# A change to a kernel

A Trainium2 kernel in raw Bass. Each change is traced through the code before it is run; then its result is given, and at the end why.

## The inputs

From the reference program:

~~~python
kernel_name = 'mk_prb_d1_jaxref_r8_41c45a'
~~~

The reference program's inputs, by name, type and shape:

~~~text
L0_attn_x: float32 [32, 256, 128]
L0_attn_Wq: float32 [128, 128]
L0_attn_bq: float32 [128]
L0_attn_Wk: float32 [128, 128]
L0_attn_bk: float32 [128]
L0_attn_Wv: float32 [128, 128]
L0_attn_bv: float32 [128]
L0_attn_Wo: float32 [128, 128]
L0_attn_bo: float32 [128]
L0_ffn_weight: float32 [128, 128]
L0_ffn_bias: float32 [128]
~~~

## The kernel

This version passes the check below.

~~~python
LOG={}
from contextlib import ExitStack
import concourse.bass as bass
from concourse import mybir
ALU = mybir.AluOpType
ACT = mybir.ActivationFunctionType
AX = mybir.AxisListType
F32 = mybir.dt.float32
F16 = mybir.dt.float16
BF16 = mybir.dt.bfloat16
I32 = mybir.dt.int32
P = 128
BATCH, SEQ, HEADS = 32, 256, 16
HEAD = P // HEADS
TILES = BATCH * SEQ // P
QUADS = HEADS // 4
SCALE = HEAD ** -0.5
EPS = 1e-5
FP8_MAX = 448.0
MAGIC = 1.5 * 2.0 ** 20
TINY = 2.0 ** -6
EXPONENT = 0x7F800000
LEAD = 5
UNROLL = 4
ROUNDS = BATCH // UNROLL
GROUP = 8
GROUPS = TILES // GROUP
GROUP_BUFS = 4
T_ID, T_COS, T_SIN, T_FLAG = 0, P, P + SEQ, P + 2 * SEQ
T_COLS = T_FLAG + 1
EVEN = {1: ("out", -2), 2: ("q", 4), 3: ("q_swapped", 4), 4: ("turn_maxima", 1), 5: ("turn_values", -1),
        6: ("k", 4), 7: ("turn_heads", -1)}
ODD = {0: ("k_swapped", 3), 1: ("out", -2), 2: ("v", 1), 4: ("turn_maxima", 1), 5: ("turn_values", -1),
       7: ("turn_heads", -1)}
LATER_GROUPS = {(-4, 0): 1, (-4, 1): 2, (-4, 2): 3, (-4, 3): 4, (-4, 4): 5, (-4, 6): 6, (-3, 0): 7}
def plan_side_jobs():
    at = {}
    for n in range(-4, BATCH + 2):
        for s in range(8):
            name, ahead = (ODD if n % 2 else EVEN).get(s, (None, 0))
            if name and 0 <= n + ahead < BATCH:
                at[name, n + ahead] = len(at)
    return at
def attention_and_ffn(nc, tables, x, wq, bq, wk, bk, wv, bv, wo, bo, wf, bf, out):
    side_at = plan_side_jobs()
    per_round = len(EVEN) * 2 + len(ODD) * 2
    def exists(it, k):
        return not isinstance(it, int) or 0 <= UNROLL * it + k < BATCH
    def batch(it, k):
        return it * UNROLL + k
    def lead_in(it):
        return isinstance(it, int) and it < 0
    def later_group(it, k, s):
        return LATER_GROUPS.get((UNROLL * it + k, s)) if lead_in(it) else None
    def side(name, it, k):
        if isinstance(it, int):
            return side_at.get((name, UNROLL * it + k), -1) + 1
        first = side_at[name, UNROLL + k]
        for r in range(1, ROUNDS - 1):
            assert side_at[name, UNROLL * r + k] == first + per_round * (r - 1)
        return it * per_round + (first - per_round + 1)
    def until(engine, semaphore, value):
        import inspect
        LOG.setdefault(inspect.currentframe().f_back.f_lineno if inspect.currentframe().f_back.f_code.co_name!='until_dma' else inspect.currentframe().f_back.f_back.f_lineno,[]).append(value if isinstance(value,int) else None)
        if not isinstance(value, int) or value > 0:
            engine.wait_ge(semaphore, value)
    def pass_wait(engine, semaphore):
        engine.sem_inc(semaphore, 1)
    def rounds(engine, body):
        body(-1)
        body(0)
        with engine.Fori(1, ROUNDS - 1) as it:
            body(it)
        body(ROUNDS - 1)
    with ExitStack() as ctx:
        def sbuf(name, shape, dt):
            return ctx.enter_context(nc.sbuf_tensor(name, shape, dt))
        def psum(name, shape, dt):
            return ctx.enter_context(nc.psum_tensor(name, shape, dt))
        def sem(name):
            return ctx.enter_context(nc.semaphore(name))
        scratch = [[nc.dram_tensor(f"scratch_{n}{r}", [P, 4, 2 * SEQ], F16, kind="Internal").ap()
                    for r in range(2)] for n in "qk"]
        table = sbuf("table", [P, T_COLS], F32)
        ident = table[:, T_ID:T_ID + P]
        cos, sin = table[:, T_COS:T_COS + SEQ], table[:, T_SIN:T_SIN + SEQ]
        ident16 = sbuf("ident16", [P, P], F16)
        identb = sbuf("identb", [P, P], BF16)
        raw = sbuf("raw", [P, 5, P], F32)
        wo_order = sbuf("wo_order", [P, P], F32)
        wqT = sbuf("wqT", [P, 2, P], F32)
        wkT = sbuf("wkT", [P, 2, P], F32)
        wvT = sbuf("wvT", [P, P], F32)
        woT = sbuf("woT", [P, P], F32)
        w8 = sbuf("w8", [P, P], BF16)
        w8T = sbuf("w8T", [P, P], BF16)
        bias_rows = sbuf("bias_rows", [3, 3, P], F32)
        bias_cols = sbuf("bias_cols", [P, 3, 3], F32)
        bv_wide = sbuf("bv_wide", [P, P], F32)
        bo_rows = sbuf("bo_rows", [P, P], F32)
        bf_rows = sbuf("bf_rows", [P, P], F32)
        small = sbuf("small", [P, 16], F32)
        quant_w = sbuf("quant_w", [P, 4, P], F32)
        fill = sbuf("fill", [P, 2, 2 * SEQ], F16)
        xg = sbuf("xg", [P, GROUP_BUFS, GROUP, P], F32)
        xn = sbuf("xn", [P, 2, GROUP, P], F32)
        stats = sbuf("stats", [P, 2, GROUP, 6], F32)
        moments = sbuf("moments", [P, 2, GROUP, 2], F32)
        spread = sbuf("spread", [P, 2, GROUP], F32)
        root = sbuf("root", [P, 2, GROUP], F32)
        rstd = sbuf("rstd", [P, 2, GROUP], F32)
        newton = sbuf("newton", [P, GROUP], F32)
        largest = sbuf("largest", [P, GROUPS], F32)
        xnT = sbuf("xnT", [P, BATCH * SEQ], F32)
        xc = sbuf("xc", [P, 2, 2 * SEQ], F32)
        turned = sbuf("turned", [P, 2, 2, 2 * SEQ], F32)
        rotated = sbuf("rotated", [P, 2 * SEQ], F32)
        parts = sbuf("parts", [P, 2, 2, 2 * SEQ], F16)
        q_stack = sbuf("q_stack", [P, UNROLL, QUADS, SEQ], F16)
        k_stack = sbuf("k_stack", [P, UNROLL, HEADS, SEQ], F16)
        maxima = sbuf("maxima", [P, 2, 2, HEADS], F16)
        max_rows = sbuf("max_rows", [HEADS, 2, SEQ], F16)
        probs = sbuf("probs", [P, 8, 2 * SEQ], F32)
        v_pad = sbuf("v_pad", [P, UNROLL, 2, HEADS, 32], F32)
        valuesT = sbuf("valuesT", [P, 2 * SEQ], F32)
        inverse = sbuf("inverse", [P, 32], F32)
        heads = sbuf("heads", [P, SEQ], F32)
        headsT = sbuf("headsT", [P, SEQ], F32)
        x8_scaled = sbuf("x8_scaled", [P, SEQ], F32)
        x8_clipped = sbuf("x8_clipped", [P, SEQ], F32)
        x8_magic = sbuf("x8_magic", [P, 2, SEQ], F32)
        x8_sum = sbuf("x8_sum", [P, SEQ], F32)
        x8 = sbuf("x8", [P, 2, SEQ], BF16)
        x_rows = sbuf("x_rows", [P, 2, 2, P], F32)
        x_bias = sbuf("x_bias", [P, 2, P], F32)
        ffn = sbuf("ffn", [P, 2, P], BF16)
        attn = sbuf("attn", [P, 2, P], F32)
        result = sbuf("result", [P, 2, 2, P], F32)
        ps_rows = [psum(f"ps_rows{r}", [P, 4, SEQ], F32) for r in range(2)]
        ps_cols = [psum(f"ps_cols{r}", [P, 2 * SEQ], F32) for r in range(2)]
        ps_values = psum("ps_values", [P, 2 * SEQ], F32)
        ps_side = psum("ps_side", [P, 2 * SEQ], F32)
        ps_side16 = ps_side[:].bitcast(F16)
        ps_sideb = ps_side[:].bitcast(BF16)
        setup_loaded = sem("setup_loaded")
        dve_step = sem("dve_step")
        stacks_cleared = sem("stacks_cleared")
        weight_largest = sem("weight_largest")
        biases_ready = sem("biases_ready")
        bias_cols_ready = sem("bias_cols_ready")
        stats_ready = sem("stats_ready")
        pool_filled = sem("pool_filled")
        biases_turned = sem("biases_turned")
        weights_turned = sem("weights_turned")
        weights_ready = sem("weights_ready")
        fill_stored = sem("fill_stored")
        weight_reduced = sem("weight_reduced")
        weight_quantised = sem("weight_quantised")
        weight8_turned = sem("weight8_turned")
        bias_summed = sem("bias_summed")
        rows_loaded = [sem(f"rows_loaded{r}") for r in range(GROUP_BUFS)]
        variance_ready = sem("variance_ready")
        root_ready = sem("root_ready")
        rstd_ready = sem("rstd_ready")
        normalised = sem("normalised")
        group_largest = sem("group_largest")
        group_turned = sem("group_turned")
        group_copied = sem("group_copied")
        largest_ready = sem("largest_ready")
        largest_reduced = sem("largest_reduced")
        scales_ready = sem("scales_ready")
        sp_passed, pool_passed, dve_passed = sem("sp_passed"), sem("pool_passed"), sem("dve_passed")
        xc_loaded = [sem(f"xc_loaded{r}") for r in range(2)]
        side_written = sem("side_written")
        side_read = sem("side_read")
        pool_rotated = sem("pool_rotated")
        high_cut = sem("high_cut")
        low_cut = sem("low_cut")
        parts_stored = [sem(f"parts_stored{c}") for c in "qk"]
        stack_loaded = [sem(f"stack_loaded{r}") for r in range(UNROLL)]
        shift_loaded = [sem(f"shift_loaded{r}") for r in range(UNROLL)]
        rows_scored = sem("rows_scored")
        rows_reduced = sem("rows_reduced")
        cols_scored = sem("cols_scored")
        probs_ready = sem("probs_ready")
        values_summed = sem("values_summed")
        values_copied = sem("values_copied")
        sums_inverted = sem("sums_inverted")
        x8_scaled_ready = sem("x8_scaled_ready")
        x8_exponent_ready = sem("x8_exponent_ready")
        x8_clipped_ready = sem("x8_clipped_ready")
        x8_magic_ready = sem("x8_magic_ready")
        x8_sum_ready = sem("x8_sum_ready")
        x8_ready = sem("x8_ready")
        x_loaded = [sem(f"x_loaded{r}") for r in range(2)]
        x_bias_ready = sem("x_bias_ready")
        result_ready = sem("result_ready")
        stored = [sem(f"stored{r}") for r in range(2)]
        amax_w, amax_w_all, scale_w, inv_w = (small[:, i:i + 1] for i in range(4))
        amax_x, amax_x_all, scale_x, inv_x = (small[:, i:i + 1] for i in range(4, 8))
        unscale = small[:, 8:9]
        SETUP_LOADS = 11
        def swapped(ap):
            return ap.rearrange("p (i two) -> p i two", two=2)
        block = ctx.enter_context(nc.Block())
        @block.sync
        def _(sp):
            def until_dma(semaphore, value):
                until(sp, semaphore, value)
                if not isinstance(value, int):
                    pass_wait(sp, sp_passed)
            sp.dma_start(table[:], tables).then_inc(setup_loaded, 16)
            for i, w in enumerate((wq, wk, wv, wo, wf)):
                sp.dma_start(raw[:, i, :], w).then_inc(setup_loaded, 16)
            for i, b in enumerate((bq, bk, bv)):
                sp.dma_start(bias_rows[i:i + 1, 0, :], b.rearrange("(one f) -> one f", one=1)).then_inc(setup_loaded, 16)
            sp.dma_start(bo_rows[:], bo.partition_broadcast(P)).then_inc(setup_loaded, 16)
            sp.dma_start(bf_rows[:], bf.partition_broadcast(P)).then_inc(setup_loaded, 16)
            until_dma(pool_filled, 5)
            for c in range(2):
                for r in range(2):
                    sp.dma_start(scratch[c][r][:, 3, :], fill[:, c, :]).then_inc(fill_stored, 16)
            until_dma(fill_stored, 64)
            def load_xc(it, k):
                if exists(it, k):
                    r = (k // 2) % 2
                    until_dma(group_copied, it + k // 4 + 1)
                    until_dma(side_written, side("v", it, k - 4))
                    src = xnT[:, bass.ds(batch(it, k) * SEQ, 2 * SEQ)]
                    sp.dma_start(xc[:, r, :], src).then_inc(xc_loaded[r], 16)
            def store_parts(c, it, k):
                if not exists(it, k):
                    return
                r = (k // 2) % 2
                pair = it * 2 + k // 2
                for b in range(2):
                    until_dma(stack_loaded[(k + b) % UNROLL], (it + (k - 4) // 4 + 1) * 80)
                until_dma(low_cut, pair * 2 + c + 1)
                one, two = (slice(0, 1), slice(1, 3)) if c == 0 else (slice(2, 3), slice(0, 2))
                sp.dma_start(scratch[c][r][:, one, :], parts[:, c, 0:1, :]).then_inc(parts_stored[c], 16)
                sp.dma_start(scratch[c][r][:, two, :], parts[:, c, :, :]).then_inc(parts_stored[c], 16)
            def load_stacks(it, k):
                if not exists(it, k):
                    return
                r, b, buf = (k // 2) % 2, k % 2, k % UNROLL
                pair = it * 2 + k // 2
                cols = slice(b * SEQ, (b + 1) * SEQ)
                until_dma(cols_scored, (batch(it, k) - 3) * HEADS)
                until_dma(parts_stored[0], pair * 32 + 32)
                src = scratch[0][r].rearrange("(t f) c w -> (f c) t w", t=QUADS)
                sp.dma_start(q_stack[:, buf], src[:, :, cols]).then_inc(stack_loaded[buf], 16)
                until_dma(parts_stored[1], pair * 32 + 32)
                src = scratch[1][r].rearrange("(t f) c w -> (f c) t w", t=QUADS)
                until_dma(stacks_cleared, 1)
                for j in range(4):
                    rows = slice(32 * j, 32 * j + 32)
                    sp.dma_start(k_stack[rows, buf, j:HEADS:4, :], src[rows, :, cols])\
                      .then_inc(stack_loaded[buf], 16)
            def load_shift(it, k):
                if not exists(it, k):
                    return
                buf = k % UNROLL
                until_dma(side_read, side("turn_maxima", it, k))
                for t in range(QUADS):
                    sp.dma_start(q_stack[3:P:32, buf, t, :], max_rows[4 * t:4 * t + 4, k % 2, :])\
                      .then_inc(shift_loaded[buf], 16)
            def store_result(it, k):
                if exists(it, k):
                    until_dma(result_ready, batch(it, k) + 1)
                    dst = out[bass.ds(batch(it, k), 1)].rearrange("o (t p) d -> p (o t) d", p=P)
                    sp.dma_start(dst, result[:, k % 2]).then_inc(stored[k % 2], 16)
            def load_x(it, k):
                if exists(it, k):
                    until_dma(x_bias_ready, batch(it, k) - 1)
                    src = x[bass.ds(batch(it, k), 1)].rearrange("o (t p) d -> p (o t) d", p=P)
                    sp.dma_start(x_rows[:, k % 2], src).then_inc(x_loaded[k % 2], 16)
            def body(it):
                for k in range(0, UNROLL, 2):
                    load_xc(it, k + 4)
                    store_result(it, k - 3)
                    load_stacks(it, k + 3)
                    load_shift(it, k + 1)
                    load_x(it, k)
                    store_parts(0, it, k + 4)
                    store_parts(1, it, k + 4)
                    store_result(it, k - 2)
                    load_x(it, k + 1)
                    load_shift(it, k + 2)
                    load_stacks(it, k + 4)
            rounds(sp, body)
            for k in (-3, -2, -1):
                store_result(ROUNDS, k)
            for r in range(2):
                until_dma(stored[r], BATCH // 2 * 16)
        @block.gpsimd
        def _(pool):
            g = nc.gpsimd
            g.memset(k_stack[:, 2:4].bitcast(F32), 0.0).then_inc(pool_filled, 1)
            g.memset(v_pad[:], 0.0).then_inc(pool_filled, 1)
            until(pool, pool_filled, 2)
            quads = v_pad[:].rearrange("p b kt (g e j) c -> p (b kt g) e j c", e=2, j=4)
            for e in range(2):
                g.memset(quads[:, :, e, :, 16 * e + 8], 1.0).then_inc(pool_filled, 1)
            def normalise(group):
                r = group % 2
                until(pool, rstd_ready, group + 1)
                until(pool, group_turned, group - 1)
                until(pool, group_largest, group - 1)
                for i in range(GROUP):
                    ins = g.tensor_scalar(xn[:, r, i, :], xg[:, group % GROUP_BUFS, i, :], moments[:, r, i, 0:1],
                                          rstd[:, r, i:i + 1], ALU.subtract, ALU.mult)
                ins.then_inc(normalised, 1)
            normalise(0)
            until(pool, setup_loaded, 16 * SETUP_LOADS)
            g.memset(fill[:, 0, :], 0.0)
            g.tensor_scalar(fill[:, 1, :], table[:, T_FLAG:T_FLAG + 1].to_broadcast([P, 2 * SEQ]), 1.0, None,
                            ALU.mult).then_inc(pool_filled, 1)
            until(pool, weight_largest, 1)
            g.partition_all_reduce(amax_w_all, amax_w, P, bass.bass_isa.ReduceOp.absmax).then_inc(weight_reduced, 1)
            normalise(1)
            normalise(2)
            def cut(c, it, k):
                if not exists(it, k):
                    return
                done = (it * 2 + k // 2) * 2 + c
                until(pool, side_read, side(("q_swapped", "k_swapped")[c], it, k))
                until(pool, low_cut, done)
                g.tensor_tensor(rotated[:], turned[:, c, 0, :], turned[:, c, 1, :], ALU.add).then_inc(pool_rotated, 1)
                until(pool, pool_rotated, done + 1)
                until(pool, parts_stored[c], (it * 2 + k // 2) * 32)
                pass_wait(pool, pool_passed)
                g.tensor_scalar(parts[:, c, 0, :], rotated[:], 1.0, None, ALU.mult).then_inc(high_cut, 1)
                until(pool, high_cut, done + 1)
                g.tensor_tensor(parts[:, c, 1, :], rotated[:], parts[:, c, 0, :], ALU.subtract).then_inc(low_cut, 1)
            def add_bias(it, k):
                if exists(it, k):
                    until(pool, x_loaded[k % 2], (it * 2 + k // 2 + 1) * 16)
                    until(pool, side_read, side("out", it, k - 1))
                    bias = bo_rows[:].rearrange("p (one d) -> p one d", one=1).to_broadcast([P, 2, P])
                    g.tensor_tensor(x_bias[:], x_rows[:, k % 2], bias, ALU.add).then_inc(x_bias_ready, 1)
            def quantise(it, k):
                if not exists(it, k):
                    return
                n = batch(it, k) + 1
                until(pool, x8_ready, n - 1)
                until(pool, x8_exponent_ready, n)
                pass_wait(pool, pool_passed)
                g.tensor_scalar(x8_magic[:, 1, :], x8_magic[:, 0, :], TINY, MAGIC, ALU.max, ALU.mult)\
                 .then_inc(x8_magic_ready, 1)
                g.tensor_scalar(x8_clipped[:], x8_scaled[:], -FP8_MAX, None, ALU.max).then_inc(x8_clipped_ready, 1)
                until(pool, x8_magic_ready, n)
                until(pool, x8_clipped_ready, n)
                g.tensor_tensor(x8_sum[:], x8_clipped[:], x8_magic[:, 1, :], ALU.add).then_inc(x8_sum_ready, 1)
                until(pool, x8_sum_ready, n)
                until(pool, side_written, side("out", it, k - 2))
                g.tensor_tensor(x8[:, k % 2, :], x8_sum[:], x8_magic[:, 1, :], ALU.subtract).then_inc(x8_ready, 1)
            def finish(it, k):
                if exists(it, k):
                    until(pool, side_read, side("out", it, k))
                    until(pool, stored[k % 2], (it * 2 + k // 2) * 16)
                    g.tensor_tensor(result[:, k % 2], attn[:], ffn[:], ALU.add).then_inc(result_ready, 1)
            def body(it):
                for k in range(UNROLL):
                    if lead_in(it) and k == 1:
                        for group in (3, 4, 5, 6):
                            normalise(group)
                    if lead_in(it) and k == 2:
                        normalise(7)
                        until(pool, largest_ready, 1)
                        g.partition_all_reduce(amax_x_all, amax_x, P, bass.bass_isa.ReduceOp.absmax)\
                         .then_inc(largest_reduced, 1)
                    if k % 2:
                        cut(1, it, k + 3)
                    finish(it, k - 2)
                    add_bias(it, k - 1)
                    if k % 2 == 0:
                        cut(0, it, k + 4)
                    quantise(it, k)
            rounds(pool, body)
            finish(ROUNDS, -2)
            add_bias(ROUNDS, -1)
            finish(ROUNDS, -1)
        @block.scalar
        def _(act):
            x_tiles = x.rearrange("b (t p) d -> (b t) p d", p=P)
            def load_group(group):
                until(act, normalised, group - GROUP_BUFS + 1)
                act.dma_start(xg[:, group % GROUP_BUFS],
                              x_tiles[group * GROUP:(group + 1) * GROUP].rearrange("t p d -> p t d"))\
                   .then_inc(rows_loaded[group % GROUP_BUFS], 16)
            def take_root(group):
                r = group % 2
                until(act, variance_ready, group + 1)
                nc.scalar.activation(root[:, r, :], spread[:, r, :], ACT.Sqrt).then_inc(root_ready, 1)
            def copy_group(group):
                r = group % 2
                until(act, group_turned, group + 1)
                nc.scalar.copy(xnT[:, group * GROUP * P:(group + 1) * GROUP * P],
                               ps_rows[r][:].rearrange("p a b -> p (a b)")).then_inc(group_copied, 1)
            for group in range(GROUP_BUFS):
                load_group(group)
            take_root(0)
            def exponentials(it, k, s):
                if not exists(it, k):
                    return
                for h in (2 * s, 2 * s + 1):
                    done = batch(it, k) * HEADS + h
                    if h % 4 == 0:
                        until(act, values_summed, batch(it, k) * QUADS + h // 4 - 1)
                    until(act, cols_scored, done + 1)
                    nc.scalar.activation(probs[:, h % 8, :], ps_cols[h % 2][:], ACT.Exp, scale=SCALE)\
                      .then_inc(probs_ready, 1)
            def side_job(it, k, s):
                name, ahead = (ODD if k % 2 else EVEN).get(s, (None, 0))
                j = k + ahead
                if name not in ("v", "turn_maxima", "turn_heads") or not exists(it, j):
                    return
                until(act, side_written, side(name, it, j))
                if name == "turn_maxima":
                    until(act, shift_loaded[(j - 2) % UNROLL], (it + (j - 2) // 4 + 1) * 64)
                    ins = nc.scalar.copy(max_rows[:, j % 2, :], ps_side16[0:HEADS, 0:SEQ])
                elif name == "turn_heads":
                    until(act, side_written, side("out", it, j - 1))
                    ins = nc.scalar.copy(headsT[:], ps_side[:, 0:SEQ])
                else:
                    until(act, values_summed, (batch(it, j) - 2) * QUADS)
                    until(act, pool_filled, 5)
                    for b in range(2):
                        src = ps_side[:, b * SEQ:(b + 1) * SEQ].rearrange("p (a e j d) -> p a e j d", e=2, j=4, d=HEAD)
                        dst = v_pad[:, (j + b) % UNROLL].rearrange("p kt (g e j) c -> p (kt g) e j c", e=2, j=4)
                        for e in range(2):
                            ins = nc.scalar.copy(dst[:, :, e, :, 16 * e:16 * e + HEAD], src[:, :, e])
                ins.then_inc(side_read, 1)
            def copy_values(it, k):
                if exists(it, k):
                    until(act, values_summed, batch(it, k) * QUADS + QUADS)
                    until(act, side_written, side("turn_values", it, k - 1))
                    nc.scalar.copy(valuesT[:], ps_values[:]).then_inc(values_copied, 1)
            def act_batch(it, k):
                for s in range(8):
                    if s == 2:
                        copy_values(it, k - 1)
                    exponentials(it, k, s)
                    side_job(it, k, s)
                    if group := later_group(it, k, s):
                        take_root(group)
                        if group >= 2:
                            copy_group(group - 2)
                        if GROUP_BUFS <= group + 2 < GROUPS:
                            load_group(group + 2)
                        if group == GROUPS - 1:
                            copy_group(group - 1)
                            copy_group(group)
            def body(it):
                for k in range(UNROLL):
                    act_batch(it, k)
            rounds(act, body)
            act_batch(ROUNDS, 0)
            act_batch(ROUNDS, 1)
        @block.vector
        def _(dve):
            v = nc.vector
            steps = [0]
            def step(ins):
                steps[0] += 1
                ins.then_inc(dve_step, 1)
                dve.wait_ge(dve_step, steps[0])
            def begin(ins):
                steps[0] += 1
                ins.then_inc(dve_step, 1)
            def scales(amax_all, scale, inverse_scale):
                step(v.tensor_scalar(scale, amax_all, 1e-12, None, ALU.max))
                step(v.reciprocal(inverse_scale, scale))
                step(v.tensor_scalar(scale, inverse_scale, FP8_MAX, FP8_MAX, ALU.mult, ALU.min))
                step(v.reciprocal(inverse_scale, scale))
            def take_stats(group, tiles):
                for i in tiles:
                    v.bn_stats(stats[:, group % 2, i, :], xg[:, group % GROUP_BUFS, i, :]).then_inc(stats_ready, 1)
            def norm_group(group):
                r = group % 2
                def fill_in(*tiles):
                    if group + 1 < GROUPS:
                        if 0 in tiles:
                            until(dve, rows_loaded[(group + 1) % GROUP_BUFS], ((group + 1) // GROUP_BUFS + 1) * 16)
                        take_stats(group + 1, tiles)
                until(dve, normalised, group - 1)
                until(dve, stats_ready, group * GROUP + GROUP)
                for i in range(GROUP):
                    ins = v.bn_aggr(moments[:, r, i, :], stats[:, r, i, :])
                step(ins)
                v.tensor_scalar(spread[:, r, :], moments[:, r, :, 1], EPS, None, ALU.add).then_inc(variance_ready, 1)
                fill_in(0, 1, 2, 3)
                until(dve, root_ready, group + 1)
                begin(v.reciprocal(rstd[:, r, :], root[:, r, :]))
                fill_in(4)
                dve.wait_ge(dve_step, steps[0])
                begin(v.tensor_tensor(newton[:], rstd[:, r, :], rstd[:, r, :], ALU.mult))
                fill_in(5)
                dve.wait_ge(dve_step, steps[0])
                begin(v.tensor_tensor(newton[:], newton[:], spread[:, r, :], ALU.mult))
                fill_in(6)
                dve.wait_ge(dve_step, steps[0])
                begin(v.tensor_scalar(newton[:], newton[:], -0.5, 1.5, ALU.mult, ALU.add))
                fill_in(7)
                dve.wait_ge(dve_step, steps[0])
                v.tensor_tensor(rstd[:, r, :], rstd[:, r, :], newton[:], ALU.mult).then_inc(rstd_ready, 1)
            def group_max(group):
                until(dve, normalised, group + 1)
                v.tensor_reduce(largest[:, group:group + 1], xn[:, group % 2].rearrange("p a b -> p (a b)"), AX.X,
                                ALU.max, apply_absolute_value=True).then_inc(group_largest, 1)
            v.memset(k_stack[:, 0:2].bitcast(F32), 0.0).then_inc(stacks_cleared, 1)
            until(dve, rows_loaded[0], 16)
            take_stats(0, range(GROUP))
            norm_group(0)
            until(dve, setup_loaded, 16 * SETUP_LOADS)
            v.tensor_reduce(amax_w, raw[:, 4, :], AX.X, ALU.max, apply_absolute_value=True).then_inc(weight_largest, 1)
            v.tensor_copy(ident16[:], ident)
            v.tensor_copy(identb[:], ident)
            def reorder(dst, src):
                for g in range(2):
                    to = dst[:, 64 * g:64 * g + 64].rearrange("p (j e d) -> p j e d", e=2, j=4)
                    v.tensor_copy(to, src[:, 64 * g:64 * g + 64].rearrange("p (e j d) -> p j e d", e=2, j=4))
            def swap(dst, src):
                v.tensor_copy(swapped(dst)[:, :, 0], swapped(src)[:, :, 1])
                return v.tensor_copy(swapped(dst)[:, :, 1], swapped(src)[:, :, 0])
            reorder(wo_order[:], raw[:, 3, :])
            reorder(bias_rows[:, 2, :], bias_rows[:, 0, :])
            swap(bias_rows[:, 1, :], bias_rows[:, 0, :]).then_inc(biases_ready, 1)
            until(dve, biases_turned, 1)
            v.tensor_copy(bias_cols[:], ps_side[:, 0:9].rearrange("p (a b) -> p a b", a=3)).then_inc(bias_cols_ready, 1)
            until(dve, bias_cols_ready, 1)
            step(v.tensor_copy(bv_wide[:], bias_cols[:, 2, 2:3].to_broadcast([P, P])))
            until(dve, weights_turned, 1)
            ps = [ps_side[:, i * P:(i + 1) * P] for i in range(4)]
            for w, p in ((wqT, ps[0]), (wkT, ps[1])):
                v.tensor_copy(w[:, 0, :], p)
                swap(w[:, 1, :], p)
            v.tensor_copy(wvT[:], ps[2])
            v.tensor_copy(woT[:], ps[3]).then_inc(weights_ready, 1)
            until(dve, weight_reduced, 1)
            scales(amax_w_all, scale_w, inv_w)
            y, m, t, z = (quant_w[:, i, :] for i in range(4))
            step(v.tensor_scalar(y, raw[:, 4, :], scale_w, FP8_MAX, ALU.mult, ALU.min))
            step(v.tensor_scalar(z, y, -FP8_MAX, None, ALU.max))
            step(v.tensor_scalar(m.bitcast(I32), z.bitcast(I32), EXPONENT, None, ALU.bitwise_and))
            step(v.tensor_scalar(t, m, TINY, MAGIC, ALU.max, ALU.mult))
            step(v.tensor_tensor(y, z, t, ALU.add))
            v.tensor_tensor(w8[:], y, t, ALU.subtract).then_inc(weight_quantised, 1)
            until(dve, weight8_turned, 1)
            v.tensor_copy(w8T[:], ps_sideb[:, 0:P])
            step(v.tensor_tensor(bo_rows[:], bo_rows[:], ps_side[:, P:2 * P], ALU.add))
            def find_scales():
                until(dve, group_largest, GROUPS)
                v.tensor_reduce(amax_x, largest[:], AX.X, ALU.max).then_inc(largest_ready, 1)
                until(dve, largest_reduced, 1)
                scales(amax_x_all, scale_x, inv_x)
                step(v.tensor_tensor(unscale, inv_x, inv_w, ALU.mult))
            def row_maxima(it, k, s):
                ka, u = k + 1 + (s + LEAD) // 8, (s + LEAD) % 8
                if not exists(it, ka):
                    return
                done = batch(it, ka) * 8 + u
                if u == 0:
                    until(dve, side_written, side("turn_maxima", it, ka - 2))
                until(dve, rows_scored, done + 1)
                v.tensor_reduce(maxima[:, ka % 2, u % 2, 4 * (u // 2):4 * (u // 2) + 4], ps_rows[u % 2][:],
                                AX.X, ALU.max, negate=True).then_inc(rows_reduced, 1)
            def side_job(it, k, s):
                name, ahead = (ODD if k % 2 else EVEN).get(s, (None, 0))
                j = k + ahead
                if name in (None, "v", "turn_maxima", "turn_heads") or not exists(it, j):
                    return
                until(dve, side_written, side(name, it, j))
                if name == "turn_values":
                    groups = ps_side[:].rearrange("p (h c) -> p h c", c=16)
                    v.reciprocal(inverse[:], groups[:, :, 8]).then_inc(sums_inverted, 1)
                    until(dve, sums_inverted, batch(it, j) + 1)
                    until(dve, side_written, side("turn_heads", it, j - 1))
                    factor = inverse[:].rearrange("p (h one) -> p h one", one=1).to_broadcast([P, 32, HEAD])
                    ins = v.tensor_tensor(heads[:].rearrange("p (h d) -> p h d", d=HEAD), groups[:, :, 0:HEAD],
                                          factor, ALU.mult)
                elif name == "out":
                    until(dve, result_ready, batch(it, j))
                    until(dve, x_bias_ready, batch(it, j) + 1)
                    bias = bf_rows[:].rearrange("p (one d) -> p one d", one=1).to_broadcast([P, 2, P])
                    both = ps_side[:].rearrange("p (a t d) -> p a t d", a=2, t=2)
                    v.scalar_tensor_tensor(ffn[:], both[:, 1], unscale, bias, ALU.mult, ALU.add)
                    ins = v.tensor_tensor(attn[:], both[:, 0], x_bias[:], ALU.add)
                else:
                    c, half = int(name[0] == "k"), int(name.endswith("swapped"))
                    until(dve, pool_rotated, (it * 2 + j // 2) * 2 + c - 1)
                    wave = (cos, sin)[half].rearrange("p (one w) -> p one w", one=1).to_broadcast([P, 2, SEQ])
                    ins = v.scalar_tensor_tensor(
                        turned[:, c, half].rearrange("p (b w) -> p b w", b=2),
                        ps_side[:].rearrange("p (b w) -> p b w", b=2), bias_cols[:, half, c:c + 1],
                        wave, ALU.add, ALU.mult)
                ins.then_inc(side_read, 1)
            def scale_x8(it, k):
                if not exists(it, k):
                    return
                until(dve, group_copied, it + k // 4 + 1)
                until(dve, x8_sum_ready, batch(it, k))
                v.tensor_scalar(x8_scaled[:], xnT[:, bass.ds(batch(it, k) * SEQ, SEQ)], scale_x, FP8_MAX,
                                ALU.mult, ALU.min).then_inc(x8_scaled_ready, 1)
                until(dve, x8_scaled_ready, batch(it, k) + 1)
                v.tensor_scalar(x8_magic[:, 0, :].bitcast(I32), x8_scaled[:].bitcast(I32), EXPONENT, None,
                                ALU.bitwise_and).then_inc(x8_exponent_ready, 1)
            def dve_batch(it, k):
                for s in range(8):
                    row_maxima(it, k, s)
                    side_job(it, k, s)
                    if s == 6:
                        scale_x8(it, k)
                    if group := later_group(it, k, s):
                        norm_group(group)
                        group_max(group - 1)
                        if group == GROUPS - 1:
                            group_max(group)
                            find_scales()
            def body(it):
                for k in range(UNROLL):
                    dve_batch(it, k)
            rounds(dve, body)
            dve_batch(ROUNDS, 0)
            dve_batch(ROUNDS, 1)
        @block.tensor
        def _(pe):
            mm = nc.tensor.matmul
            until(pe, biases_ready, 1)
            for i in range(3):
                ins = nc.tensor.transpose(ps_side[:, 3 * i:3 * i + 3], bias_rows[:, i, :], ident[0:3, 0:3])
            ins.then_inc(biases_turned, 1)
            until(pe, bias_cols_ready, 1)
            for i in range(3):
                nc.tensor.transpose(ps_side[:, i * P:(i + 1) * P], raw[:, i, :], ident)
            nc.tensor.transpose(ps_side[:, 3 * P:4 * P], wo_order[:], ident).then_inc(weights_turned, 1)
            until(pe, weights_ready, 1)
            until(pe, weight_quantised, 1)
            nc.tensor.transpose(ps_sideb[:, 0:P], w8[:], identb[:])
            mm(ps_side[:, P:2 * P], bv_wide[:], woT[:], start=True, stop=True).then_inc(weight8_turned, 1)
            def turn_group(group):
                r = group % 2
                until(pe, normalised, group + 1)
                until(pe, group_copied, group - 1)
                for i in range(GROUP):
                    ins = nc.tensor.transpose(ps_rows[r][:].rearrange("p a b -> p (a b)")[:, i * P:(i + 1) * P],
                                              xn[:, r, i, :], ident)
                ins.then_inc(group_turned, 1)
            turn_group(0)
            def score_rows(it, k, s):
                ka, u = k + 1 + (s + LEAD) // 8, (s + LEAD) % 8
                if not exists(it, ka):
                    return
                done, buf = batch(it, ka) * 8 + u, ka % UNROLL
                t, half = u // 2, u % 2
                if u == 0:
                    until(pe, stack_loaded[buf], (it + ka // 4 + 1) * 80)
                if isinstance(it, int) and batch(it, ka) == 0 and u == 0:
                    until(pe, group_copied, GROUPS)
                until(pe, rows_reduced, done - 1)
                for a in range(2):
                    ins = mm(ps_rows[u % 2][:, 2 * a:2 * a + 2, :], q_stack[:, buf, t, half * P:(half + 1) * P],
                             k_stack[:, buf, 4 * t + 2 * a:4 * t + 2 * a + 2, :], start=True, stop=True)
                ins.then_inc(rows_scored, 1)
            def score_cols(it, k, s):
                if not exists(it, k):
                    return
                buf = k % UNROLL
                if s == 0:
                    until(pe, shift_loaded[buf], (it + k // 4 + 1) * 64)
                for h in (2 * s, 2 * s + 1):
                    done = batch(it, k) * HEADS + h
                    until(pe, probs_ready, done - 1)
                    for kt in range(2):
                        ins = mm(ps_cols[h % 2][:, kt * SEQ:(kt + 1) * SEQ], k_stack[:, buf, h, kt * P:(kt + 1) * P],
                                 q_stack[:, buf, h // 4, :], start=True, stop=True)
                    ins.then_inc(cols_scored, 1)
            def sum_values(it, k, s):
                k, s = (k, s - 2) if s >= 2 else (k - 1, s + 6)
                if not exists(it, k):
                    return
                buf, t, kt = k % UNROLL, s // 2, s % 2
                g, e = t // 2, t % 2
                if kt == 0:
                    until(pe, probs_ready, batch(it, k) * HEADS + 4 * t + 4)
                if s == 0:
                    until(pe, values_copied, batch(it, k))
                    until(pe, side_read, side("v", it, k - k % 2))
                for j in range(4):
                    h = 4 * t + j
                    ins = mm(ps_values[32 * j:32 * j + 32, g * SEQ:(g + 1) * SEQ], v_pad[:, buf, kt, h, :],
                             probs[:, h % 8, kt * SEQ:(kt + 1) * SEQ],
                             start=(e == 0 and kt == 0), stop=(e == 1 and kt == 1))
                if kt == 1:
                    ins.then_inc(values_summed, 1)
            def side_job(it, k, s):
                name, ahead = (ODD if k % 2 else EVEN).get(s, (None, 0))
                j = k + ahead
                if name is None or not exists(it, j):
                    return
                until(pe, side_read, side(name, it, j) - 1)
                r = (j // 2) % 2
                if name[0] in "qk":
                    w = (wqT, wkT)[int(name[0] == "k")]
                    until(pe, xc_loaded[r], (it + j // 4 + 1) * 16)
                    ins = mm(ps_side[:], w[:, int(name.endswith("swapped")), :], xc[:, r, :], start=True, stop=True)
                elif name == "v":
                    until(pe, xc_loaded[r], (it + j // 4 + 1) * 16)
                    for i in range(4):
                        ins = mm(ps_side[:, i * P:(i + 1) * P], xc[:, r, i * P:(i + 1) * P], wvT[:],
                                 start=True, stop=True)
                elif name == "turn_maxima":
                    until(pe, rows_reduced, batch(it, j) * 8 + 8)
                    for half in range(2):
                        ins = nc.tensor.transpose(ps_side16[0:HEADS, half * P:(half + 1) * P],
                                                  maxima[:, j % 2, half, :], ident16[:])
                elif name == "turn_values":
                    until(pe, values_copied, batch(it, j) + 1)
                    for g in range(2):
                        for half in range(2):
                            to = (2 * half + g) * P
                            ins = nc.tensor.transpose(ps_side[:, to:to + P],
                                                      valuesT[:, g * SEQ + half * P:g * SEQ + (half + 1) * P], ident)
                elif name == "turn_heads":
                    until(pe, side_read, side("turn_values", it, j))
                    for half in range(2):
                        ins = nc.tensor.transpose(ps_side[:, half * P:(half + 1) * P],
                                                  heads[:, half * P:(half + 1) * P], ident)
                else:
                    until(pe, side_read, side("turn_heads", it, j))
                    until(pe, x8_ready, batch(it, j) + 1)
                    for half in range(2):
                        mm(ps_side[:, half * P:(half + 1) * P], headsT[:, half * P:(half + 1) * P], woT[:],
                           start=True, stop=True)
                    for half in range(2):
                        ins = mm(ps_side[:, SEQ + half * P:SEQ + (half + 1) * P], x8[:, j % 2, half * P:(half + 1) * P],
                                 w8T[:], start=True, stop=True)
                ins.then_inc(side_written, 1)
            def pe_batch(it, k):
                for s in range(8):
                    score_rows(it, k, s)
                    score_cols(it, k, s)
                    sum_values(it, k, s)
                    side_job(it, k, s)
                    if group := later_group(it, k, s - 1):
                        turn_group(group)
            def body(it):
                for k in range(UNROLL):
                    pe_batch(it, k)
            rounds(pe, body)
            pe_batch(ROUNDS, 0)
            pe_batch(ROUNDS, 1)
_INS = ["L0_attn_x", "L0_attn_Wq", "L0_attn_bq", "L0_attn_Wk", "L0_attn_bk", "L0_attn_Wv", "L0_attn_bv",
        "L0_attn_Wo", "L0_attn_bo", "L0_ffn_weight", "L0_ffn_bias"]
def constant_tables():
    import numpy as np
    half = P // 2
    steps = np.arange(half, dtype=np.float32) / np.float32(half)
    frequency = np.float32(1.0) / np.power(np.float32(10000.0), steps, dtype=np.float32)
    angle = np.arange(SEQ, dtype=np.float32)[None, :] * frequency[:, None]
    t = np.zeros((P, T_COLS), np.float32)
    t[:, T_ID:T_ID + P] = np.eye(P, dtype=np.float32)
    t[:, T_COS:T_COS + SEQ] = np.repeat(np.cos(angle, dtype=np.float32), 2, axis=0)
    t[:, T_SIN:T_SIN + SEQ] = np.repeat(np.sin(angle, dtype=np.float32), 2, axis=0)
    t[0::2, T_SIN:T_SIN + SEQ] *= np.float32(-1.0)
    t[0::HEAD, T_FLAG] = 1.0
    return t
def kernel(**inputs):
    import numpy as np
    from concourse import bacc
    from concourse.bass_utils import run_bass_kernel_spmd
    nc = bacc.Bacc("TRN2", target_bir_lowering=False, num_devices=1)
    arrays = {"tables": constant_tables()}
    args = [nc.dram_tensor("tables", (P, T_COLS), F32, kind="ExternalInput").ap()]
    for name in _INS:
        a = np.ascontiguousarray(inputs[name])
        arrays[f"in_{name}"] = a
        args.append(nc.dram_tensor(f"in_{name}", a.shape, mybir.dt.from_np(a.dtype), kind="ExternalInput").ap())
    out = nc.dram_tensor("out", (BATCH, SEQ, P), F32, kind="ExternalOutput").ap()
    attention_and_ffn(nc, *args, out)
    r = run_bass_kernel_spmd(nc, [arrays], core_ids=[0])
    return r.results[0]["out"]
~~~

## The check

Each version is built for the chip and then run in the instruction-level simulator with its race detector on. The run must end, and the outputs must be finite and agree with the reference within bounds. A version can fail by a data race, a semaphore race, a deadlock, NaN or inf, wrong values, a read of memory that it has not written, or a refusal by the build. The simulator fills memory that was never written with NaN and refuses most reads of bytes that still belong to an earlier tile.

## Change 1, to the kernel above

~~~diff
--- before.py
+++ after.py
@@ -26,13 +26,14 @@
 GROUP = 8
 GROUPS = TILES // GROUP
 GROUP_BUFS = 4
+POOL_TILES = 3
 T_ID, T_COS, T_SIN, T_FLAG = 0, P, P + SEQ, P + 2 * SEQ
 T_COLS = T_FLAG + 1
 EVEN = {1: ("out", -2), 2: ("q", 4), 3: ("q_swapped", 4), 4: ("turn_maxima", 1), 5: ("turn_values", -1),
         6: ("k", 4), 7: ("turn_heads", -1)}
 ODD = {0: ("k_swapped", 3), 1: ("out", -2), 2: ("v", 1), 4: ("turn_maxima", 1), 5: ("turn_values", -1),
        7: ("turn_heads", -1)}
-LATER_GROUPS = {(-4, 0): 1, (-4, 1): 2, (-4, 2): 3, (-4, 3): 4, (-4, 4): 5, (-4, 6): 6, (-3, 0): 7}
+LATER_GROUPS = {(-4, 1): 2, (-4, 2): 3, (-4, 3): 4, (-4, 4): 5, (-4, 6): 6, (-3, 0): 7}
 def plan_side_jobs():
     at = {}
     for n in range(-4, BATCH + 2):
@@ -163,7 +164,9 @@
         root_ready = sem("root_ready")
         rstd_ready = sem("rstd_ready")
         normalised = sem("normalised")
+        pool_normalised = sem("pool_normalised")
         group_largest = sem("group_largest")
+        wide_ready = sem("wide_ready")
         group_turned = sem("group_turned")
         group_copied = sem("group_copied")
         largest_ready = sem("largest_ready")
@@ -306,10 +309,10 @@
                 until(pool, rstd_ready, group + 1)
                 until(pool, group_turned, group - 1)
                 until(pool, group_largest, group - 1)
-                for i in range(GROUP):
+                for i in range(GROUP - POOL_TILES, GROUP):
                     ins = g.tensor_scalar(xn[:, r, i, :], xg[:, group % GROUP_BUFS, i, :], moments[:, r, i, 0:1],
                                           rstd[:, r, i:i + 1], ALU.subtract, ALU.mult)
-                ins.then_inc(normalised, 1)
+                ins.then_inc(pool_normalised, 1)
             normalise(0)
             until(pool, setup_loaded, 16 * SETUP_LOADS)
             g.memset(fill[:, 0, :], 0.0)
@@ -385,6 +388,7 @@
             x_tiles = x.rearrange("b (t p) d -> (b t) p d", p=P)
             def load_group(group):
                 until(act, normalised, group - GROUP_BUFS + 1)
+                until(act, pool_normalised, group - GROUP_BUFS + 1)
                 act.dma_start(xg[:, group % GROUP_BUFS],
                               x_tiles[group * GROUP:(group + 1) * GROUP].rearrange("t p d -> p t d"))\
                    .then_inc(rows_loaded[group % GROUP_BUFS], 16)
@@ -400,6 +404,16 @@
             for group in range(GROUP_BUFS):
                 load_group(group)
             take_root(0)
+            until(act, weights_turned, 1)
+            turned_weights = [ps_side[:, i * P:(i + 1) * P] for i in range(4)]
+            for w, p in ((wqT, turned_weights[0]), (wkT, turned_weights[1])):
+                nc.scalar.copy(w[:, 0, :], p)
+                nc.scalar.copy(swapped(w[:, 1, :])[:, :, 0], swapped(p)[:, :, 1])
+                nc.scalar.copy(swapped(w[:, 1, :])[:, :, 1], swapped(p)[:, :, 0])
+            nc.scalar.copy(wvT[:], turned_weights[2])
+            nc.scalar.copy(woT[:], turned_weights[3]).then_inc(weights_ready, 1)
+            take_root(1)
+            copy_group(0)
             def exponentials(it, k, s):
                 if not exists(it, k):
                     return
@@ -444,12 +458,10 @@
                     side_job(it, k, s)
                     if group := later_group(it, k, s):
                         take_root(group)
-                        if group >= 2:
-                            copy_group(group - 2)
+                        copy_group(group - 1)
                         if GROUP_BUFS <= group + 2 < GROUPS:
                             load_group(group + 2)
                         if group == GROUPS - 1:
-                            copy_group(group - 1)
                             copy_group(group)
             def body(it):
                 for k in range(UNROLL):
@@ -483,7 +495,7 @@
                         if 0 in tiles:
                             until(dve, rows_loaded[(group + 1) % GROUP_BUFS], ((group + 1) // GROUP_BUFS + 1) * 16)
                         take_stats(group + 1, tiles)
-                until(dve, normalised, group - 1)
+                until(dve, pool_normalised, group - 1)
                 until(dve, stats_ready, group * GROUP + GROUP)
                 for i in range(GROUP):
                     ins = v.bn_aggr(moments[:, r, i, :], stats[:, r, i, :])
@@ -501,11 +513,18 @@
                 fill_in(6)
                 dve.wait_ge(dve_step, steps[0])
                 begin(v.tensor_scalar(newton[:], newton[:], -0.5, 1.5, ALU.mult, ALU.add))
-                fill_in(7)
                 dve.wait_ge(dve_step, steps[0])
                 v.tensor_tensor(rstd[:, r, :], rstd[:, r, :], newton[:], ALU.mult).then_inc(rstd_ready, 1)
+                fill_in(7)
+                until(dve, rstd_ready, group + 1)
+                until(dve, group_turned, group - 1)
+                for i in range(GROUP - POOL_TILES):
+                    ins = v.tensor_scalar(xn[:, r, i, :], xg[:, group % GROUP_BUFS, i, :], moments[:, r, i, 0:1],
+                                          rstd[:, r, i:i + 1], ALU.subtract, ALU.mult)
+                ins.then_inc(normalised, 1)
             def group_max(group):
                 until(dve, normalised, group + 1)
+                until(dve, pool_normalised, group + 1)
                 v.tensor_reduce(largest[:, group:group + 1], xn[:, group % 2].rearrange("p a b -> p (a b)"), AX.X,
                                 ALU.max, apply_absolute_value=True).then_inc(group_largest, 1)
             v.memset(k_stack[:, 0:2].bitcast(F32), 0.0).then_inc(stacks_cleared, 1)
@@ -529,14 +548,9 @@
             until(dve, biases_turned, 1)
             v.tensor_copy(bias_cols[:], ps_side[:, 0:9].rearrange("p (a b) -> p a b", a=3)).then_inc(bias_cols_ready, 1)
             until(dve, bias_cols_ready, 1)
-            step(v.tensor_copy(bv_wide[:], bias_cols[:, 2, 2:3].to_broadcast([P, P])))
-            until(dve, weights_turned, 1)
-            ps = [ps_side[:, i * P:(i + 1) * P] for i in range(4)]
-            for w, p in ((wqT, ps[0]), (wkT, ps[1])):
-                v.tensor_copy(w[:, 0, :], p)
-                swap(w[:, 1, :], p)
-            v.tensor_copy(wvT[:], ps[2])
-            v.tensor_copy(woT[:], ps[3]).then_inc(weights_ready, 1)
+            v.tensor_copy(bv_wide[:], bias_cols[:, 2, 2:3].to_broadcast([P, P])).then_inc(wide_ready, 1)
+            norm_group(1)
+            group_max(0)
             until(dve, weight_reduced, 1)
             scales(amax_w_all, scale_w, inv_w)
             y, m, t, z = (quant_w[:, i, :] for i in range(4))
@@ -626,6 +640,15 @@
         @block.tensor
         def _(pe):
             mm = nc.tensor.matmul
+            def turn_group(group):
+                r = group % 2
+                until(pe, normalised, group + 1)
+                until(pe, pool_normalised, group + 1)
+                until(pe, group_copied, group - 1)
+                for i in range(GROUP):
+                    ins = nc.tensor.transpose(ps_rows[r][:].rearrange("p a b -> p (a b)")[:, i * P:(i + 1) * P],
+                                              xn[:, r, i, :], ident)
+                ins.then_inc(group_turned, 1)
             until(pe, biases_ready, 1)
             for i in range(3):
                 ins = nc.tensor.transpose(ps_side[:, 3 * i:3 * i + 3], bias_rows[:, i, :], ident[0:3, 0:3])
@@ -634,19 +657,12 @@
             for i in range(3):
                 nc.tensor.transpose(ps_side[:, i * P:(i + 1) * P], raw[:, i, :], ident)
             nc.tensor.transpose(ps_side[:, 3 * P:4 * P], wo_order[:], ident).then_inc(weights_turned, 1)
+            turn_group(0)
             until(pe, weights_ready, 1)
+            until(pe, wide_ready, 1)
             until(pe, weight_quantised, 1)
             nc.tensor.transpose(ps_sideb[:, 0:P], w8[:], identb[:])
             mm(ps_side[:, P:2 * P], bv_wide[:], woT[:], start=True, stop=True).then_inc(weight8_turned, 1)
-            def turn_group(group):
-                r = group % 2
-                until(pe, normalised, group + 1)
-                until(pe, group_copied, group - 1)
-                for i in range(GROUP):
-                    ins = nc.tensor.transpose(ps_rows[r][:].rearrange("p a b -> p (a b)")[:, i * P:(i + 1) * P],
-                                              xn[:, r, i, :], ident)
-                ins.then_inc(group_turned, 1)
-            turn_group(0)
             def score_rows(it, k, s):
                 ka, u = k + 1 + (s + LEAD) // 8, (s + LEAD) % 8
                 if not exists(it, ka):
@@ -742,8 +758,10 @@
                     score_cols(it, k, s)
                     sum_values(it, k, s)
                     side_job(it, k, s)
-                    if group := later_group(it, k, s - 1):
-                        turn_group(group)
+                    if group := later_group(it, k, s):
+                        turn_group(group - 1)
+                        if group == GROUPS - 1:
+                            turn_group(group)
             def body(it):
                 for k in range(UNROLL):
                     pe_batch(it, k)
~~~

### Trace

1. Diff inventory.
 - `POOL_TILES = 3`; group 1 leaves `LATER_GROUPS`.
 - New semaphores `pool_normalised` and `wide_ready`.
 - Pool `normalise` covers tiles 5..7 of `xn[:, r]` and increments `pool_normalised`.
 - `load_group` gains a second wait.
 - ScalarE gets the copies of `ps_side` into `wqT`, `wkT`, `wvT`, `woT`, then `take_root(1)` and `copy_group(0)`; later it runs `copy_group(group - 1)`.
 - VectorE `norm_group` moves `fill_in(7)` behind the `rstd` write, then normalises tiles 0..4 and increments `normalised`; `group_max` waits on both counts.
 - VectorE setup loses the weight copies and the wait on `weights_turned`; `bv_wide` signals `wide_ready`; `norm_group(1)` and `group_max(0)` enter setup.
 - TensorE: `turn_group` moves up, gains a wait, `turn_group(0)` runs before `weights_ready`; later it runs `turn_group(group - 1)` at step s.

2. Is all of `xn` written before it is read? VectorE writes `range(5)`, Pool `range(5, 8)`: eight disjoint tiles. The readers are `turn_group` and `group_max`, and each waits for `normalised` and `pool_normalised` at group + 1. Each counter rises once per group on one engine. Closed.

3. Is `xn[:, r]` overwritten too early? The old contents belong to group - 2.
 - Pool waits `group_turned, group - 1` and `group_largest, group - 1`, covering both readers.
 - VectorE waits `group_turned, group - 1`; the other reader, `group_max(group - 2)`, is an earlier VectorE instruction. For group 2, `group_max(0)` stands in setup. For group 7, `group_max(5)` follows `norm_group(6)`. Between each read and the new write stand completed `dve_step` waits on later VectorE instructions, and the Trainium skill states that VectorE's queue is strict FIFO.

4. Are `moments`, `rstd` and `xg` safe under the split?
 - `bn_aggr` of a group waits `pool_normalised, group - 1`, so Pool has finished group - 2; VectorE's own reads lie earlier on its queue, with completed `dve_step` waits on later VectorE instructions in between.
 - The Trainium skill warns that a per-partition scalar can be read stale on VectorE without a semaphore. Here `until(dve, rstd_ready, group + 1)` stands before the `tensor_scalar`, and `moments` was closed by `step(ins)`.
 - `xg[group % 4]` is reloaded after both counts reach group - 3. Load 4 needs 1 and 1, load 7 needs 4 and 4. The `bn_stats` readers precede VectorE's normalisation of that group.

5. Does moving `fill_in(7)` upset `stats_ready`? The next `norm_group` waits for group * 8 + 8. For group 1 that is 16: eight from `take_stats(0, ...)`, eight from group 0's fills 0..3, 4, 5, 6, 7. All are issued before the wait. The buffer `stats[:, (group + 1) % 2]` was last read by `bn_aggr` of group - 1, closed by its step. The `begin` after `fill_in(6)` still meets its wait on `steps[0]`.

6. Weight copies on ScalarE. TensorE writes four transposes into `ps_side`, the last increments `weights_turned`; ScalarE waits for 1, reads fp32 PSUM and writes fp32 SBUF, legal by the Trainium skill's access table. `swapped(p)` is a stride-two view of 64 pairs and matches its destination. Does TensorE overwrite `ps_side` too early? The `ps_sideb` transpose waits `weights_ready`, raised by the last ScalarE copy on a FIFO queue. VectorE no longer waits on `weights_turned`, but next touches `ps_side` after `weight8_turned`. Nothing else there depended on the removed wait.

7. Is `bv_wide` ordered for the matmul? Its writer increments `wide_ready`, TensorE waits for 1. `woT` comes through `weights_ready`, `w8` and `identb` through `weight_quantised`. `ident` for the early `turn_group(0)` comes through `biases_ready`, which VectorE raises after all setup loads. Closed.

8. Can setup deadlock? VectorE finishes `norm_group(0)` with `root_ready` 1 from `take_root(0)`, which precedes ScalarE's wait for `weights_turned`. VectorE raises `biases_ready` and `bias_cols_ready`; TensorE raises `weights_turned`. ScalarE copies, then runs `take_root(1)`, whose `variance_ready` 2 comes from the head of `norm_group(1)`. Loads 0..3 were all issued first, so `rows_loaded[2]` at 16 arrives for group 1's fill. `group_max(0)` needs Pool's `normalise(0)`, which needs `rstd_ready` 1 only. `turn_group(0)` needs both counts at 1, then `copy_group(0)` follows. Pool reaches `normalise(1)` after `weight_largest`, already raised. No cycle.

9. The lead-in by hand.
 - (-4, 1), group 2: TensorE turns group 1 (counts 2, 2). VectorE needs `group_turned` 1 and `root_ready` 3; ScalarE gives the root before `copy_group(1)` and load 4. `group_max(1)` needs Pool's group 1, done.
 - (-4, 2), group 3: "q" needs `xc_loaded`, which needs `group_copied` 1 from setup. `norm_group(3)` needs `group_turned` 2 and load 4; both belong to the previous step. TensorE turns group 2, whose Pool part needs `group_largest` 1.
 - (-4, 3), group 4: `normalise(3)` stands behind Pool's `cut(0, ...)`, which waits for `q_swapped`. Could TensorE's `turn_group(3)` block that? The `q_swapped` matmul is issued before it and VectorE's side job before `norm_group(4)`, so the cut runs. `norm_group(4)` itself needs `group_turned` 3, from group 2.
 - (-4, 4) and (-4, 6): groups 4 and 5 are turned; loads 6 and 7 were issued at groups 4 and 5, before the fills that need them.
 - (-3, 0), group 7: `k_swapped` precedes the normalisation on both engines, so `cut(1, ...)` can pass and Pool reaches `normalise(7)`, which needs `group_turned` 6 and `group_largest` 6. `norm_group(7)` needs `pool_normalised` 6. TensorE turns 6 and 7 with `group_copied` 5 and 6. `group_max(6)`, `group_max(7)` and `find_scales` follow, with `group_largest` reaching 8.

10. PSUM reuse: `turn_group` waits `group_copied, group - 1` before rewriting `ps_rows[r]`, and ScalarE copies groups 0..7 each once. The first `score_rows` falls at n = -2 and waits `group_copied, GROUPS`. Loads of `xc` wait for the group holding their four batches. No two engines share a bank unordered.

11. Values: the same subtract and multiply with the same scalars runs on VectorE, whose compute the Trainium skill gives as fp32. Two extra semaphores stay below the 256 on the core, of which some are reserved, and SBUF does not grow.

12. Weighing: no fault was met. The riskiest new access is VectorE writing tiles 0..4 of `xn[:, r]` over group - 2, closed by `until(dve, group_turned, group - 1)` and by the completed `dve_step` waits that stand between `group_max(group - 2)` and the write on VectorE. The forecast is that the version passes.

Verdict before the run: it passes the check (chance of passing: 88 in 100).

### Result

The version failed with a data race.

~~~text
PsumBankConflict: PSUM bank conflict (core 0): PE WRITE(ps_side) and the earlier DVE READ(ps_side) both use PSUM bank 7, partitions 0-31, and nothing orders them: the earlier instruction is DVE instruction #87 and engine PE is only synchronized with DVE instructions through #85.
Prior Instruction I-1939 : DVE TensorTensor out=[dt.float32@bo_rows_set:[[128, 128], [1, 128]]] in=[dt.float32@bo_rows_set:[[128, 128], [1, 128]], dt.float32@ps_side_set+128:[[512, 128], [1, 128]]] op=AluOpType.add  update:S[dve_step]++1
Current Instruction I-2865 :  PE Matmult wait:S[xc_loaded0]>=16 out=[dt.float32@ps_side_set:[[512, 128], [1, 512]]] in=[dt.float32@xc_set:[[1024, 128], [1, 512]], dt.float32@wqT_set:[[256, 128], [1, 128]]] start_tensor_calc=True stop_tensor_calc=True tile_size=(128, 128) tile_position=(0, 0)  update:S[side_written]++1
~~~

## Trying a fix

The message pairs TensorE's write of `ps_side` with VectorE's earlier read of it, instruction #87, the setup add into `bo_rows`; TensorE is synchronised with VectorE only through #85. The writer is the "q" matmul at (-4, 2), which waits for `xc_loaded0`. Before the change, `turn_group(1)` ran after step 1 side work and needed `normalised` 2, hence `rstd_ready` 2 from `norm_group(1)`, which VectorE ran after that add. Moving `norm_group(1)` ahead of the add removed this order: both counts at 2 now precede it, and `turn_group(2)` comes only after "q". The `w8T` copy of the same bank is exposed likewise. TensorE must wait for the add before its rounds. The declared, unused `bias_summed` can carry that, leaving the earlier normalisation in place.

~~~diff
--- before.py
+++ after.py
@@ -563,5 +563,6 @@
             until(dve, weight8_turned, 1)
             v.tensor_copy(w8T[:], ps_sideb[:, 0:P])
-            step(v.tensor_tensor(bo_rows[:], bo_rows[:], ps_side[:, P:2 * P], ALU.add))
+            v.tensor_tensor(bo_rows[:], bo_rows[:], ps_side[:, P:2 * P], ALU.add).then_inc(bias_summed, 1)
+            until(dve, bias_summed, 1)
             def find_scales():
                 until(dve, group_largest, GROUPS)
@@ -664,4 +665,5 @@
             nc.tensor.transpose(ps_sideb[:, 0:P], w8[:], identb[:])
             mm(ps_side[:, P:2 * P], bv_wide[:], woT[:], start=True, stop=True).then_inc(weight8_turned, 1)
+            until(pe, bias_summed, 1)
             def score_rows(it, k, s):
                 ka, u = k + 1 + (s + LEAD) // 8, (s + LEAD) % 8
~~~

The add signals after both VectorE reads of the bank, and TensorE waits before any side matmul, so the conflict closes. `step` loses one count, but its Python counter drops with it, and VectorE still waits for the add. A deadlock is the new risk: after `weight8_turned` VectorE needs nothing more from TensorE to reach the add, so none is expected. Another order lost by the moved setup work could still surface. Chance of passing: 88 in 100.

The patched version passed the check.

The run bears out the missing order between VectorE's setup reads and TensorE's next write, and that the added wait builds no deadlock; the patched version was not run on a chip. The patch cures the fault. "both counts at 2 now precede it" is too strong: Pool's count can reach 2 before the add, but nothing orders it there. TensorE gives up overlapping `turn_group(1)` with the add; the wait could stand before the first "q" matmul.

## Why change 1 failed

One rule decides the case: when VectorE has read a PSUM bank, TensorE's next write of it in the same 32-partition quadrants needs a wait that proves the read finished. The Trainium skill's PSUM page says that an overlap raises `PSUM_COLLISION` and returns wrong reads, so a run on the chip can go wrong; whether the two accesses do overlap there was not tried. Before the change, the protection was incidental, in part through the normalisation counts.

The trace in hindsight. Step 6 stopped short. It wrote that VectorE "next touches `ps_side` after `weight8_turned`. Nothing else there depended on the removed wait", which tests the read against the TensorE write before it and never against the one after it. Step 9 then recorded that at (-4, 1) "TensorE turns group 1 (counts 2, 2)" without noticing that neither count now depends on the `bo_rows` add. Step 10 closed with "No two engines share a bank unordered" after checking `ps_rows` alone; that sentence is false for `ps_side`.

The printed code showed it: `"q"` at (-4, 2) is job 0, so `until(pe, side_read, side(name, it, j) - 1)` asks for 0 and emits no wait. No TensorE wait between raising `weight8_turned` and that job names anything that VectorE raises behind the add. The finding of no deadlock in steps 8 and 9 holds, and the patched version ran to its end.

To carry over. When a block that raises a semaphore moves earlier on its engine, list what stood ahead of it and has now fallen behind. For each PSUM read among those, find the wait that still orders the next TensorE write of that bank.
